# A change to a kernel

A Trainium2 kernel in raw Bass for eight cores. Each change is traced through the code before it is run; then its result is given, and at the end why.

## The inputs

From the reference program:

~~~python
kernel_name = 'mk_sandwich_d1_jaxref_1024_57324f'
def setup_inputs(seed: int = 0):
    np.random.seed(seed)
    _w = jnp.asarray
    def _L0_attn_setup():
        import jax, jax.numpy as jnp
        import numpy as np
        EMBED_DIM = 1024
        EXPAND_RATIO = 128
        B, N = (4, 2048)
        def _rmsnorm(x, w, eps=1e-06):
            return x * jax.lax.rsqrt(jnp.mean(x * x, axis=-1, keepdims=True) + eps) * w
        def _gla_scan(q, k, v, g):
            b, n, h, d = q.shape
            qs, ks_, vs, gs = (jnp.moveaxis(t, 1, 0) for t in (q, k, v, g))
            S0 = jnp.zeros((b, h, d, d), dtype=q.dtype)
            def step(S, inp):
                q_t, k_t, v_t, g_t = inp
                S = jnp.exp(g_t)[..., :, None] * S + k_t[..., :, None] * v_t[..., None, :]
                o_t = jnp.einsum('bhk,bhkv->bhv', q_t, S)
                return (S, o_t)
            _, outs = jax.lax.scan(step, S0, (qs, ks_, vs, gs))
            return jnp.moveaxis(outs, 0, 1)
        key = jax.random.key(seed)
        ks = jax.random.split(key, 6)
        std = 0.02
        d = EMBED_DIM
        return {'x': jax.random.normal(ks[0], (B, N, d), dtype=jnp.float32), 'Wq': jax.random.normal(ks[1], (d, d), dtype=jnp.float32) * std, 'Wk': jax.random.normal(ks[2], (d, d), dtype=jnp.float32) * std, 'Wv': jax.random.normal(ks[3], (d, d), dtype=jnp.float32) * std, 'Wo': jax.random.normal(ks[4], (d, d), dtype=jnp.float32) * std, 'norm_w': jnp.ones((d,), dtype=jnp.float32)}
    _L0_attn_in = _L0_attn_setup()
    def _L0_ffn_setup():
        import jax, jax.numpy as jnp
        import numpy as np
        DIM = 1024
        def _reference_tuple_inner(x, W_r, W_k, W_v, mu_r, mu_k):
            B, T, C = x.shape
            x_prev = jnp.concatenate([jnp.zeros((B, 1, C), x.dtype), x[:, :-1, :]], axis=1)
            xr = mu_r * x + (1.0 - mu_r) * x_prev
            xk = mu_k * x + (1.0 - mu_k) * x_prev
            r = jax.nn.sigmoid(jnp.einsum('btc,dc->btd', xr, W_r))
            k = jnp.einsum('btc,dc->btd', xk, W_k)
            k_act = jnp.square(jax.nn.relu(k))
            out = r * jnp.einsum('btc,dc->btd', k_act, W_v)
            new_state = x[:, -1, :]
            return (out, new_state)
        key = jax.random.key(seed)
        ks = jax.random.split(key, 6)
        B, T, C = (8, 2048, DIM)
        x = jax.random.normal(ks[0], (B, T, C), dtype=jnp.float32)
        s = 1.0 / np.sqrt(C)
        W_r = jax.random.uniform(ks[1], (C, C), jnp.float32, -s, s)
        W_k = jax.random.uniform(ks[2], (C, C), jnp.float32, -s, s)
        W_v = jax.random.uniform(ks[3], (C, C), jnp.float32, -s, s)
        mu_r = jax.random.uniform(ks[4], (C,), jnp.float32)
        mu_k = jax.random.uniform(ks[5], (C,), jnp.float32)
        return {'x': x, 'W_r': W_r, 'W_k': W_k, 'W_v': W_v, 'mu_r': mu_r, 'mu_k': mu_k}
    _L0_ffn_in = _L0_ffn_setup()
    _d = {
        "L0_attn_x": _L0_attn_in["x"],
        "L0_attn_Wq": _L0_attn_in["Wq"],
        "L0_attn_Wk": _L0_attn_in["Wk"],
        "L0_attn_Wv": _L0_attn_in["Wv"],
        "L0_attn_Wo": _L0_attn_in["Wo"],
        "L0_attn_norm_w": _L0_attn_in["norm_w"],
        "L0_ffn_W_r": _L0_ffn_in["W_r"],
        "L0_ffn_W_k": _L0_ffn_in["W_k"],
        "L0_ffn_W_v": _L0_ffn_in["W_v"],
        "L0_ffn_mu_r": _L0_ffn_in["mu_r"],
        "L0_ffn_mu_k": _L0_ffn_in["mu_k"],
    }
    _x0 = _d["L0_attn_x"]
    _d["L0_attn_x"] = jax.random.normal(jax.random.fold_in(jax.random.key(seed), 1), (2, 16384, 1024), dtype=_x0.dtype)
    del _x0
    return _d
~~~

## The kernel

This version passes the check below. Parts that the changes do not touch are left out, as marked.

~~~python
import numpy as np
import concourse.bass as bass
import concourse.mybir as mybir
from concourse.bass_utils import run_bass_kernel_spmd
from contextlib import ExitStack
F32 = mybir.dt.float32
BF16 = mybir.dt.bfloat16
AF = mybir.ActivationFunctionType
ALU = mybir.AluOpType
D = 1024
NCH = 8
H = 8
HD = 128
CH = 128
TILE = 256
# ... lines 16 to 20 left out
class Bld:
    ENGS = ("sync", "vector", "scalar", "gpsimd", "tensor")
    def __init__(self, nc, ctx, sem_names):
        self.nc = nc
        self.block = ctx.enter_context(nc.Block())
        self.sem = {}
        self.cnt = {}
        for name in sem_names:
            self.sem[name] = ctx.enter_context(nc.semaphore(name))
            self.cnt[name] = 0
        self.q = {e: [] for e in self.ENGS}
    def op(self, eng, fn, wait=(), inc=(), nop=False):
        wmax = {}
        for s, v in wait:
            if v > 0:
                wmax[s] = max(v, wmax.get(s, 0))
        waits = tuple((self.sem[s], v) for s, v in wmax.items())
        ev = None
        incs = []
        for s, k in inc:
            self.cnt[s] += k
            incs.append((self.sem[s], k))
            ev = (s, self.cnt[s])
        def closure(e, fn=fn, waits=waits, incs=tuple(incs), nop=nop):
            for sem, v in waits:
                e.wait_ge(sem, v)
# ... lines 47 to 49 left out
            for sem, k in incs:
                ins.then_inc(sem, k)
        self.q[eng].append(closure)
        return ev
    def wait(self, eng, *evs):
# ... lines 55 to 58 left out
        waits = tuple((self.sem[s], v) for s, v in wmax.items())
        def closure(e, waits=waits):
            for sem, v in waits:
                e.wait_ge(sem, v)
# ... lines 63 to 73 left out
    def ev(self, s):
        return (s, self.cnt[s])
def build_program(tok, warm):
# ... lines 77 to 81 left out
    w_in = {nm: nc.dram_tensor(nm, [D, D], F32, kind="ExternalInput").ap()
            for nm in ("wqT", "wkT", "wvT", "woT", "wrT", "wk2T", "wv2T")}
    nwv = nc.dram_tensor("nwv", [128, NCH], F32, kind="ExternalInput").ap()
    murv = nc.dram_tensor("murv", [128, NCH], F32, kind="ExternalInput").ap()
    mukv = nc.dram_tensor("mukv", [128, NCH], F32, kind="ExternalInput").ap()
    identv = nc.dram_tensor("identv", [128, 128], F32, kind="ExternalInput").ap()
    mask4v = nc.dram_tensor("mask4v", [128, 512], BF16, kind="ExternalInput").ap()
    outN = nc.dram_tensor("outN", [tok - warm, D], F32, kind="ExternalOutput").ap()
    oh_scr = nc.dram_tensor("oh_scr", [nt * 128, NCH * TILE], BF16).ap()
    ol_scr = nc.dram_tensor("ol_scr", [nt * 128, NCH * TILE], BF16).ap()
    xNc = xN.rearrange("(n p) d -> p n d", p=128)
    outNc = outN.rearrange("(n p) d -> p n d", p=128)
# ... lines 94 to 101 stand in the diff
    mask4 = sb(ctx, "mask4", [128, 512], BF16)
    onescb = sb(ctx, "onescb", [128, 1], BF16)
    ident = sb(ctx, "ident", [128, 128], F32)
    nw = sb(ctx, "nw", [128, NCH], F32)
    mur = sb(ctx, "mur", [128, NCH], F32)
    muk = sb(ctx, "muk", [128, NCH], F32)
    b_p44 = sb(ctx, "b_p44", [128, 1], F32)
    b_m44 = sb(ctx, "b_m44", [128, 1], F32)
    mhalf = sb(ctx, "mhalf", [128, 1], F32)
    rrc = sb(ctx, "rrc", [128, ncol], F32)
# ... lines 112 to 119 left out
    wst = sb(ctx, "wst", [128, 2, D], F32)
    ring = [ctx.enter_context(nc.psum_tensor(f"ps{i}", [128, 512], F32)) for i in range(8)]
    def vop(fn, *waits, nop=False):
        return op("vector", fn, wait=[("V", C["V"])] + list(waits), inc=[("V", 1)], nop=nop)
    def sop(fn, *waits):
        return op("scalar", fn, wait=[("S", C["S"])] + list(waits), inc=[("S", 1)])
    def gop(fn, *waits):
        return op("gpsimd", fn, wait=[("G", C["G"])] + list(waits), inc=[("G", 1)])
    def dma(out, in_, sem, *waits):
        return op("sync", lambda e: e.dma_start(out=out, in_=in_), wait=waits, inc=[(sem, 16)])
    for t, val in ((onescb, 1.0), (b_p44, MSH), (b_m44, -MSH), (mhalf, -0.5)):
        vop(lambda e, t=t, val=val: e.memset(t[:], val), nop=True)
    ev_set = ev("V")
    ring_free = [[] for _ in ring]
    ring_n = [0]
    def take():
# ... lines 136 to 176 stand in the diff
        i, bank = take()
        hs = slice(half * 512, (half + 1) * 512)
        wv = list(waits) + ring_free[i]
        for ci in range(NCH):
            for n, (xo, wo) in enumerate(((xh, wh), (xh, wl), (xl, wh))):
                first, last = ci == 0 and n == 0, ci == NCH - 1 and n == 2
                op("tensor", lambda e, xo=xo, wo=wo, ci=ci, first=first, last=last: e.matmul(
                    bank[:], xo[:, ci, js], wo[:, ci, hs], start=first, stop=last),
                   wait=wv if first else (), inc=[("T", 1)] if last else ())
        return i, bank, ev("T")
    def feat_job(wh, wl, xh, xl, i2, ts, *waits):
        i, bank = take()
        wv = list(waits) + ring_free[i]
        for k in range(2):
            ds = slice((2 * i2 + k) * 128, (2 * i2 + k + 1) * 128)
            os = slice(k * TILE + ts.start, k * TILE + ts.stop)
            for ci in range(NCH):
                for n, (wo, xo) in enumerate(((wh, xh), (wh, xl), (wl, xh))):
                    first = k == 0 and ci == 0 and n == 0
                    last = k == 1 and ci == NCH - 1 and n == 2
                    op("tensor", lambda e, xo=xo, wo=wo, ci=ci, os=os, ds=ds, first=first,
                       last=last: e.matmul(bank[:, os], wo[:, ci, ds], xo[:, ci, ts],
                                           start=first, stop=last),
                       wait=wv if first else (), inc=[("T", 1)] if last else ())
        return i, bank[:].rearrange("p (k n) -> p k n", n=TILE)[:, :, ts], ev("T")
    def abreast(jobs, evs, between={}):
        got = [take() for _ in jobs]
        for ci in range(NCH):
            if ci in between:
                between[ci]()
            for (parts, waits), (i, bank) in zip(jobs, got):
                for k, (cs, (sh, sl), (mh, ml)) in enumerate(parts):
                    for n, (so, mo) in enumerate(((sh, mh), (sh, ml), (sl, mh))):
                        first = ci == 0 and k == 0 and n == 0
                        last = ci == NCH - 1 and k == len(parts) - 1 and n == 2
                        wv = waits + ring_free[i] if first else []
                        if k == 0 and n == 0:
                            wv = wv + [evs(ci)]
                        op("tensor", lambda e, cs=cs, so=so, mo=mo, ci=ci, bank=bank,
                           first=first, last=last: e.matmul(bank[:, cs], so(ci), mo(ci),
                                                            start=first, stop=last),
                           wait=wv, inc=[("T", 1)] if last else ())
                if ci == NCH - 1:
                    yield i, bank, ev("T")
# ... lines 221 to 223 left out
    def norm_cols(k, halves, waits, col=None):
        for h, src in enumerate(halves):
            vop(lambda e, src=src, h=h: e.bn_stats(st6[:, k, 6 * h:6 * h + 6], src), *waits[h])
# ... lines 227 to 233 left out
        else:
            ev1 = vop(lambda e: e.tensor_scalar(v1[:, k:k + 1], mv[:, k, 1:2],
                                                rr2c[:, col:col + 1], EPS_LN,
                                                ALU.mult, ALU.add), *v1_free[k])
            evp = gop(lambda e: e.tensor_tensor(rs[:, k:k + 1], v1[:, k:k + 1], mhalf[:],
                                                ALU.pow), ev1, *rs_free[k])
            v1_free[k] = [evp]
            evp = vop(lambda e: e.tensor_tensor(aa[:, k:k + 1], rs[:, k:k + 1],
                                                rrc[:, col:col + 1], ALU.mult),
                      evp, *ab_free[k])
            rs_free[k] = [evp]
# ... lines 245 to 254 stand in the diff
    for i in (odd, even):
        lnh[i] = sb(ctxA, f"lnh{i}", [128, NCH, TILE], BF16)
        lnl[i] = sb(ctxA, f"lnl{i}", [128, NCH, TILE], BF16)
    kf = sb(ctxA, "kf", [128, H, TILE], F32)
    qs = sb(ctxA, "qs", [128, H, TILE], F32)
    ebq = sb(ctxA, "ebq", [128, H, CH], F32)
    ebk = sb(ctxA, "ebk", [128, H, CH], F32)
    gb = sb(ctxA, "gb", [128, H, TILE], F32)
    pl = sb(ctxA, "pl", [128, H], F32)
    qt_h = sb(ctxA, "qt_h", [128, 2, H, CH], BF16)
    qt_l = sb(ctxA, "qt_l", [128, 2, H, CH], BF16)
    kt_h = sb(ctxA, "kt_h", [128, 2, H, CH], BF16)
# ... lines 267 to 277 stand in the diff
        qs0 = sb(early, "qs0", [128, H, CH], F32)
# ... lines 279 to 286 stand in the diff
    Ax_l = sb(ctxA, "Ax_l", [128, 2, 512], BF16)
    os_h = sb(ctxA, "os_h", [128, H, TILE], BF16)
    os_l = sb(ctxA, "os_l", [128, H, TILE], BF16)
    osq = sb(ctxA, "osq", [128, H * CH], BF16)
    at = {"xt": [], "lnT": [[], []], "kf": [], "qs": [], "gb": [], "ebq": [], "ebk": [], "pl": [],
          "qt": [[], []], "kt": [[], []], "kx": [[], [], []], "vt": [[], [], []], "A": [],
          "Ax": [], "os": [], "osq": [], "rv": [[], []]}
    ck = {}
    def half_of(p):
        return (1,) if p == 0 else (0, 1)
    def span_of(p):
        return slice(128, 256) if p == 0 else slice(0, TILE)
# ... lines 299 to 302 left out
    def ln_of(p, j=None):
        if p == 0:
            return lnh0, lnl0, slice(0, CH)
        js = slice(0, TILE) if j is None else slice(j * CH, (j + 1) * CH)
# ... lines 307 to 314 left out
    ln_ab = {}
# ... lines 316 to 320 left out
    def ln_apply(p):
        for j in half_of(p):
            xj = x_of(p, j)
            k = j if p else 4
            evn = sop(lambda e, k=k, xj=xj: e.activation(
                out=xj, in_=xj, func=AF.Identity, scale=aa[:, k:k + 1],
                bias=bb[:, k:k + 1]), ln_ab[p, j])
            ab_free[k] = [evn]
            ln_ab[p, j] = evn
    def turn_x(p, js=None, banks=None):
        for j in js or half_of(p):
            xj = x_of(p, j)
            dh, dl, js = ln_of(p, j)
            free = at["lnT"][p % 2] if p else []
            for g in range(2):
                i, bank = (banks[g], ring[banks[g]]) if banks else take()
                for b in range(4):
                    c = 4 * g + b
# ... lines 339 to 345 stand in the diff
                evh = sop(lambda e, g=g, js=js, dh=dh, b3=b3: e.activation(
                    out=dh[:, 4 * g:4 * g + 4, js], in_=b3, func=AF.Copy), evt, *free)
                evl = vop(lambda e, g=g, js=js, dh=dh, dl=dl, b3=b3: e.tensor_tensor(
                    dl[:, 4 * g:4 * g + 4, js], b3, dh[:, 4 * g:4 * g + 4, js],
                    ALU.subtract), evh)
                ring_free[i] = [evl]
        if p == 0:
            at["kf0"] = [evt]
        else:
            at["xt"] = [evt]
        ck[p] = dict(lnT=evl)
    def put_k(p, i, bank, evt, blocks):
        kp, _, _, fs = own(p)
# ... lines 359 to 361 left out
        ring_free[i] = [ck[p]["kf"]]
    def put_q(p, i, bank, evt, blocks):
        _, qp, _, fs = own(p)
        ck[p]["q"] = sop(lambda e: e.activation(out=qp[:, blocks, fs], in_=bank,
                                                func=AF.Silu), evt, *at["qs"])
        ring_free[i] = [ck[p]["q"]]
    def put_v(p, j, half, i, bank, evt):
        sl = (2 * p - 1 + j) % 3
        h4 = slice(4 * half, 4 * half + 4)
        b3 = bank[:].rearrange("p (h d) -> p h d", d=HD)
        evh = sop(lambda e: e.activation(out=vt_h[:, sl, h4, :], in_=b3, func=AF.Copy),
                  evt, *at["vt"][sl])
        evl = vop(lambda e: e.tensor_tensor(vt_l[:, sl, h4, :], b3, vt_h[:, sl, h4, :],
                                            ALU.subtract), evh)
        ring_free[i] = [evl]
        ck[p][f"v{j}"] = evl
        if p:
            at["lnT"][p % 2] = [evt]
# ... lines 380 to 386 stand in the diff
        evg = sop(lambda e: e.activation(out=gp[:, :, fs], in_=kp[:, :, fs], func=AF.Sigmoid),
                  *at["gb"])
        ck[p]["k"] = gop(lambda e: e.tensor_scalar(
            out=kp[:, :, fs], in0=kp[:, :, fs], scalar1=-1.0, scalar2=1.0, op0=ALU.mult,
            op1=ALU.add), evg)
# ... lines 392 to 402 stand in the diff
            evb = op("vector", lambda e, h=h: e.tensor_tensor_scan(
                gp[:, h, js], gp[:, h, js], gp[:, h, js], 0.0, ALU.add, ALU.bypass),
                wait=[("V", C["V"]), ck[p]["g"]] if h == 0 else (), inc=[("V", 1)], nop=True)
        ck[p][f"b{j}"] = evb
    def prep_qk(p, j):
        n = 2 * p - 1 + j
        kp, qp, gp, js = own(p, j)
        sl = n % 2
        c, evb = ck[p], ck[p][f"b{j}"]
        ev_eq = sop(lambda e: e.activation(out=ebq[:], in_=gp[:, :, js], func=AF.Exp,
# ... lines 413 to 451 left out
    def gla_scores(p, j):
        n = 2 * p - 1 + j
        sl, sx = n % 2, (n - 1) % 3
        c = ck[p]
        got = []
        for g4 in range(2):
            i, bank = take()
            for m in range(12):
# ... lines 460 to 462 left out
                op("tensor", lambda e, ko=ko, qo=qo, h=h, cs=cs, m=m, bank=bank: e.matmul(
                    bank[:, cs], ko[:, sl, h, :], qo[:, sl, h, :], start=m == 0, stop=m == 11),
                   wait=[c[f"kt{j}"], c[f"qt{j}"]] + ring_free[i] if m == 0 else (),
# ... lines 466 to 472 left out
        for g4, (i, bank, evh) in enumerate(got):
# ... lines 474 to 478 left out
        if n > 0:
            bp, bj = before(p, j)
            ev_kx = ck[bp][f"kx{bj}"]
            for g4 in range(2):
                i, bank = take()
                for m in range(12):
# ... lines 485 to 487 left out
                    op("tensor", lambda e, ko=ko, qo=qo, h=h, cs=cs, m=m, bank=bank: e.matmul(
                        bank[:, cs], ko[:, sx, h, :], qo[:, sl, h, :], start=m == 0,
                        stop=m == 11),
                       wait=[ev_kx] + ring_free[i] if m == 0 else (),
# ... lines 492 to 502 left out
    def gla_out(p, j):
        n = 2 * p - 1 + j
        js = slice(j * 128, (j + 1) * 128)
        c = ck[p]
        s0, s1 = n % 3, (n - 1) % 3
        for g4 in range(2):
# ... lines 509 to 514 left out
            for k, (sv, pairs, waits) in enumerate(parts):
                for m in range(12):
# ... lines 517 to 520 left out
                    op("tensor", lambda e, vo=vo, ao=ao, sv=sv, h=h, cs=cs, g4=g4, first=first,
                       last=last, bank=bank: e.matmul(
                           bank[:, cs], vo[:, sv, h, :], ao[:, g4, cs], start=first, stop=last),
                       wait=waits + (ring_free[i] if first else []) if m == 0 else (),
# ... lines 525 to 540 left out
    def gla_rms(p, j):
        n = 2 * p - 1 + j
        i, bank = take()
        for h in range(H):
            op("tensor", lambda e, h=h: e.matmul(
                bank[:, 0:1], osq[:, h * 128:(h + 1) * 128], onescb[:], start=h == 0,
                stop=h == H - 1),
               wait=[ck[p][f"sq{j}"], ev_set] + ring_free[i] if h == 0 else (),
               inc=[("T", 1)] if h == H - 1 else ())
        evt = ev("T")
        at["osq"] = [evt]
        ev1 = vop(lambda e: e.tensor_scalar(rv[:, j:j + 1], bank[:, 0:1], INV_D, EPS_RMS,
                                            ALU.mult, ALU.add), evt, *at["rv"][j])
        ring_free[i] = [ev1]
        evp = gop(lambda e: e.tensor_tensor(rrc[:, n:n + 1], rv[:, j:j + 1], mhalf[:], ALU.pow),
                  ev1, ev_set)
        at["rv"][j] = [evp]
        rr_ev[n] = gop(lambda e: e.tensor_tensor(rr2c[:, n:n + 1], rrc[:, n:n + 1],
                                                 rrc[:, n:n + 1], ALU.mult))
        c = ck[p]
        c["rms"] = evt
    o_ev = {}
    def store_o(p):
        ts = span_of(p)
        evo = ck[p]["o1"]
# ... lines 566 to 593 stand in the diff
        return [(slice(n * w, (n + 1) * w),
                 tuple(lambda ci, t=t, b=b: t[:, ci, b * 128:(b + 1) * 128] for t in (wh, wl)),
                 tuple(lambda ci, t=t: t[:, ci, ts] for t in (xh, xl)))
                for n, b in enumerate(blocks)], [ck[p]["lnT"]]
    def in_bank(bank, p):
        return bank[:].rearrange("p (k n) -> p k n", n=CH if p == 0 else TILE)
    wide = [(0, range(0, 4)), (0, range(4, 8))] + [(1, range(b, b + 2)) for b in (0, 2, 4, 6)]
# ... lines 601 to 643 stand in the diff
    scan(1, 0)
    prep_qk(0, 1)
    v_job(1, 0, 0)
    prep_x(0, 1)
    prep_qk(1, 0)
    v_job(1, 0, 1)
    prep_x(1, 0)
    scan(1, 1)
    v_job(1, 1, 0)
    v_job(1, 1, 1)
# ... lines 654 to 660 stand in the diff
        if p == 2:
            gla_out(0, 1)
        gate(p)
        gla_scores(p - 1, 0)
        if p == 2:
            gla_rms(0, 1)
            store_o(0)
        q_job(p, 0)
        q_job(p, 1)
# ... lines 670 to 682 left out
        gla_rms(p - 1, 1)
        store_o(p - 1)
        prep(p, 0)
        v_job(p, 0, 1)
        v_job(p, 1, 0)
        prep(p, 1)
        v_job(p, 1, 1)
        bld.flush()
    ctxA.close()
# ... lines 692 to 704 stand in the diff
    xk_h = sbB("xk_h", [128, NCH, TILE], BF16)
    xk_l = sbB("xk_l", [128, NCH, TILE], BF16)
    lnd = sbB("lnd", [128, 2, D], F32)
    x2_1 = sbB("x2_1", [128, 2, D], F32)
    xm = sbB("xm", [128, 2, D], F32)
    ln2T = sbB("ln2T", [128, NCH, TILE + 1], F32)
    xr_h = sbB("xr_h", [128, NCH, TILE], BF16)
    xr_l = sbB("xr_l", [128, NCH, TILE], BF16)
# ... lines 713 to 734 stand in the diff
                        col=2 * q - 1 + j)
        evx = sop(lambda e: e.activation(out=xb[:, j, :], in_=xb[:, j, :], func=AF.Identity,
                                         bias=bb[:, j:j + 1]), evb, bt["x2_ld"][q % 2])
        for h, (i, bank, _) in enumerate(got):
            hs = slice(h * 512, (h + 1) * 512)
            evv = vop(lambda e, hs=hs, bank=bank: e.scalar_tensor_tensor(
                xb[:, j, hs], bank[:], aa[:, j:j + 1], xb[:, j, hs], ALU.mult, ALU.add), evx)
            ring_free[i] = [evv]
        ab_free[j] = [evv]
        k = 2 + j
        evb = norm_cols(k, [xb[:, j, 0:512], xb[:, j, 512:1024]], [[], []])
        evn = sop(lambda e: e.activation(out=lnd[:, j, :], in_=xb[:, j, :], func=AF.Identity,
                                         scale=aa[:, k:k + 1], bias=bb[:, k:k + 1]),
                  evb, *bt["mixed"])
        ab_free[k] = [evn]
        bt["ln2"][j] = evn
# ... lines 751 to 753 left out
    def turn_chunk(j):
        for g in range(2):
            i, bank = take()
            for b in range(4):
                c = 4 * g + b
                op("tensor", lambda e, b=b, c=c, bank=bank: e.transpose(
                    bank[:, b * 128:(b + 1) * 128], lnd[:, j, c * 128:(c + 1) * 128], ident[:]),
                   wait=[bt["ln2"][j]] + ring_free[i] if b == 0 else (),
# ... lines 762 to 764 left out
            evs = sop(lambda e, g=g, bank=bank: e.activation(
# ... lines 766 to 773 left out
    def mix(mu, dst_h, dst_l, free):
        for g in range(2):
            m4 = xm[:, g, :].rearrange("p (c n) -> p c n", n=TILE)
            for b in range(4):
                c = 4 * g + b
                evm = vop(lambda e, b=b, c=c, m4=m4: e.scalar_tensor_tensor(
                    m4[:, b, :], dmix[:, c, :], mu[:, c:c + 1], ln2T[:, c, 0:TILE],
                    ALU.mult, ALU.add), *bt["xm"][g], ev_c)
            evh = sop(lambda e, g=g, m4=m4: e.activation(
                out=dst_h[:, 4 * g:4 * g + 4, :], in_=m4, func=AF.Copy), evm, *free)
            evl = vop(lambda e, g=g, m4=m4: e.tensor_tensor(
                dst_l[:, 4 * g:4 * g + 4, :], m4, dst_h[:, 4 * g:4 * g + 4, :], ALU.subtract),
                evh)
            bt["xm"][g] = [evl]
        bt["mixed"] = [evl]
        return evl
    def wk2_tile(q):
# ... lines 791 to 800 stand in the diff
                      evt, *bt["xm"][i2 % 2])
            ring_free[i] = [evr]
            evq = vop(lambda e, kr=kr: e.tensor_tensor(kr, kr, kr, ALU.mult), evr)
            cs = slice(2 * i2, 2 * i2 + 2)
            evh = sop(lambda e, cs=cs, kr=kr: e.activation(out=kc_h[:, cs, :], in_=kr,
                                                           func=AF.Copy), evq, *bt["kc_mm"])
            bt["xm"][i2 % 2] = [vop(lambda e, cs=cs, kr=kr: e.tensor_tensor(
                kc_l[:, cs, :], kr, kc_h[:, cs, :], ALU.subtract), evh)]
        bt["kc"] = ev("V")
        bt["xk_mm"] = [evt]
    def wr_tile(q):
# ... lines 812 to 819 stand in the diff
                    evt, *bt["rf"][j])
                ring_free[i] = [evs]
        bt["xr_mm"] = [evt]
        bt["r"] = evs
# ... lines 824 to 830 stand in the diff
            hs = slice(h * 512, (h + 1) * 512)
            ring_free[i] = [vop(lambda e, hs=hs, bank=bank: e.tensor_tensor(
                rf[:, j, hs], bank[:], rf[:, j, hs], ALU.mult), evt, bt["r"])]
        k = 4 + j
        evb = norm_cols(k, [rf[:, j, 0:512], rf[:, j, 512:1024]], [[], []])
        evx = sop(lambda e: e.activation(out=xb[:, j, :], in_=xb[:, j, :], func=AF.Identity,
                                         bias=bb[:, k:k + 1]), evb)
        evv = vop(lambda e: e.scalar_tensor_tensor(
            xb[:, j, :], rf[:, j, :], aa[:, k:k + 1], xb[:, j, :], ALU.mult, ALU.add), evx)
        ab_free[k] = [evv]
# ... lines 841 to 888 stand in the diff
    bt["mixed"] = [c["used"]["kf"]]
    bt["x2_free"][1] = [c["used"]["qs"]]
# ... lines 891 to 949 stand in the diff
        if more:
            carry()
            turn_chunk(0)
            turn_chunk(1)
            diff()
            bt["xk"] = mix(muk, xk_h, xk_l, bt["xk_mm"])
        wv2_chunk(q, 0)
        if more:
            bt["xr"] = mix(mur, xr_h, xr_l, bt["xr_mm"])
# ... lines 959 to 962 left out
    bld.wait("sync", ev("SB0"), ev("SB1"), ev("SO"))
# ... lines 964 to 967 left out
_WARM = 128
_SLICE = 4096
def _consts():
    import ml_dtypes
    tri = np.triu(np.ones((128, 128), dtype=np.float32))
    mask4 = np.tile(tri, (1, 4)).astype(ml_dtypes.bfloat16)
# ... lines 974 to 992 left out
def kernel(L0_attn_x, L0_attn_Wq, L0_attn_Wk, L0_attn_Wv, L0_attn_Wo, L0_attn_norm_w,
           L0_ffn_W_r, L0_ffn_W_k, L0_ffn_W_v, L0_ffn_mu_r, L0_ffn_mu_k):
    x = np.asarray(L0_attn_x, dtype=np.float32)
    B, N, _ = x.shape
# ... lines 997 to 1000 left out
    for core in range(8):
# ... lines 1002 to 1014 left out
    for core in range(8):
# ... lines 1016 to 1018 left out
~~~

## The check

Each version is built for the chip and then run in the instruction-level simulator with its race detector on. The run must end, and the outputs must be finite and agree with the reference within bounds. A version can fail by a data race, a semaphore race, a deadlock, NaN or inf, wrong values, a read of memory that it has not written, or a refusal by the build. The simulator fills memory that was never written with NaN and refuses most reads of bytes that still belong to an earlier tile.

## Change 1, to the kernel above

~~~diff
--- before.py
+++ after.py
@@ -94,8 +94,9 @@
     def o_dram(scr, p):
         return scr[p * 128:(p + 1) * 128, :].rearrange("p (c n) -> p c n", n=TILE)
     ctx = ExitStack()
-    bld = Bld(nc, ctx, ["LC", "LX", "LX0", "LX1", "LO", "SO", "SB0", "SB1", "LS0", "LS1", "LS2", "LS3",
-                        "V", "S", "G", "T"])
+    sets = {"wk": 0, "wq": 1, "wv": 2, "wo": 0, "wk2": 1, "wr": 2, "wv2": 0}
+    bld = Bld(nc, ctx, ["LC", "LI", "LX", "LX0", "LX1", "LO0", "LO1", "SO", "SB0", "SB1",
+                        "V", "S", "G", "T"] + [f"W{i}{ci}" for i in range(3) for ci in range(NCH)])
     op, ev, C = bld.op, bld.ev, bld.cnt
     def sb(stack, name, shape, dt):
         return stack.enter_context(nc.sbuf_tensor(name, shape, dt))
@@ -136,41 +137,44 @@
         i = ring_n[0] % len(ring)
         ring_n[0] += 1
         return i, ring[i]
-    slots = [wst[:, i, :] for i in range(2)]
-    slot_ev = [[] for _ in range(4)]
-    n_stage = [0]
-    def stager(src_ap, dst_h, dst_l, home, done, scale_nw=False):
-        srcc = src_ap.rearrange("(c p) n -> p c n", p=128)
-        def load(ci):
-            i = n_stage[0] % len(slots)
-            n_stage[0] += 1
-            return i, dma(slots[i], srcc[:, ci, :], f"LS{i}", *slot_ev[i])
-        def split(ci, i, evl):
-            sl = slots[i]
-            if scale_nw:
-                evh = sop(lambda e: e.activation(out=dst_h[:, ci, :], in_=sl, func=AF.Identity,
-                                                 scale=nw[:, ci:ci + 1]), evl, ev_c, *home)
-                done[0] = vop(lambda e: e.scalar_tensor_tensor(
-                    dst_l[:, ci, :], sl, nw[:, ci:ci + 1], dst_h[:, ci, :], ALU.mult,
-                    ALU.subtract), evh)
+    W, W32 = {}, {}
+    land, split_ev = {}, {}
+    wst_free = [[], []]
+    def home(stack, nm):
+        with ExitStack() as raw:
+            W32[nm] = sb(raw, nm + "_f", [128, NCH, D], F32)
+        W[nm] = sb(stack, nm, [128, NCH, 2, D], BF16)
+    def pair(nm):
+        return W[nm][:, :, 0, :], W[nm][:, :, 1, :]
+    def place(nm, ci):
+        return W32[nm][:, ci + 2, :] if ci + 2 < NCH else wst[:, ci + 2 - NCH, :]
+    def fetch(nm, cis, *free):
+        srcc = w_in[nm + "T"].rearrange("(c p) n -> p c n", p=128)
+        for ci in cis:
+            w = wst_free[ci + 2 - NCH] if ci + 2 >= NCH else []
+            land[nm, ci] = dma(place(nm, ci), srcc[:, ci, :], f"W{sets[nm]}{ci}", *free, *w)
+    def split(nm, *cis, free=()):
+        wh, wl = pair(nm)
+        for ci in cis:
+            sl = place(nm, ci)
+            w = [land[nm, ci]] + ([split_ev[nm, ci - 2]] if ci >= 2 else list(free))
+            if nm == "wo":
+                evh = sop(lambda e, ci=ci, sl=sl: e.activation(
+                    out=wh[:, ci, :], in_=sl, func=AF.Identity, scale=nw[:, ci:ci + 1]),
+                    ev_c, *w)
+                evl = vop(lambda e, ci=ci, sl=sl: e.scalar_tensor_tensor(
+                    wl[:, ci, :], sl, nw[:, ci:ci + 1], wh[:, ci, :], ALU.mult, ALU.subtract),
+                    evh)
             else:
-                evh = sop(lambda e: e.activation(out=dst_h[:, ci, :], in_=sl, func=AF.Copy),
-                          evl, *home)
-                done[0] = vop(lambda e: e.tensor_tensor(
-                    dst_l[:, ci, :], sl, dst_h[:, ci, :], ALU.subtract), evh)
-            slot_ev[i] = [done[0]]
-        for ci in range(NCH):
-            i, evl = load(ci)
-            yield
-            split(ci, i, evl)
-    def run(gens, n):
-        for _ in range(n):
-            while gens:
-                try:
-                    next(gens[0])
-                    break
-                except StopIteration:
-                    gens.pop(0)
+                evh = sop(lambda e, ci=ci, sl=sl: e.activation(out=wh[:, ci, :], in_=sl,
+                                                               func=AF.Copy), *w)
+                evl = vop(lambda e, ci=ci, sl=sl: e.tensor_tensor(
+                    wl[:, ci, :], sl, wh[:, ci, :], ALU.subtract), evh)
+            split_ev[nm, ci] = evl
+            if ci + 2 >= NCH:
+                wst_free[ci + 2 - NCH] = [evl]
+    def whole(nm):
+        return split_ev[nm, NCH - 1]
     def chunk(j):
         return slice(j * CH, (j + 1) * CH)
     def tok_job(xh, xl, js, wh, wl, half, *waits):
@@ -245,10 +249,8 @@
         return vop(lambda e: e.tensor_scalar(bb[:, k:k + 1], mv[:, k, 0:1], aa[:, k:k + 1], -1.0,
                                              ALU.mult, ALU.mult), evp, *ab_free[k])
     ctxA = ExitStack()
-    wA = {}
     for nm in ("wk", "wq", "wv"):
-        wA[nm + "h"] = sb(ctxA, nm + "h", [128, NCH, D], BF16)
-        wA[nm + "l"] = sb(ctxA, nm + "l", [128, NCH, D], BF16)
+        home(ctxA, nm)
     xt = sb(ctxA, "xt", [128, 2, D], F32)
     odd, even = (nt - 2) % 2, (nt - 1) % 2
     lnh, lnl = [None, None], [None, None]
@@ -267,11 +269,9 @@
     kt_l = sb(ctxA, "kt_l", [128, 2, H, CH], BF16)
     vt_h = sb(ctxA, "vt_h", [128, 3, H, HD], BF16)
     vt_l = sb(ctxA, "vt_l", [128, 3, H, HD], BF16)
+    kx_h = sb(ctxA, "kx_h", [128, 3, H, CH], BF16)
+    kx_l = sb(ctxA, "kx_l", [128, 3, H, CH], BF16)
     with ExitStack() as early:
-        sb(early, "kx_h0", [128, H, CH], BF16)
-        slots.append(sb(early, "wst2", [128, D], F32)[:])
-        sb(early, "kx_l0", [128, H, CH], BF16)
-        slots.append(sb(early, "wst3", [128, D], F32)[:])
         with ExitStack() as first:
             xt0 = sb(first, "xt0", [128, 1, D], F32)
         kf0 = sb(early, "kf0", [128, H, CH], F32)
@@ -279,8 +279,6 @@
         gb0 = sb(early, "gb0", [128, H, CH], F32)
         lnh0 = sb(early, "lnh_0", [128, NCH, CH], BF16)
         lnl0 = sb(early, "lnl_0", [128, NCH, CH], BF16)
-    kx_h = sb(ctxA, "kx_h", [128, 3, H, CH], BF16)
-    kx_l = sb(ctxA, "kx_l", [128, 3, H, CH], BF16)
     A_h = sb(ctxA, "A_h", [128, 2, 512], BF16)
     A_l = sb(ctxA, "A_l", [128, 2, 512], BF16)
     Ax_h = sb(ctxA, "Ax_h", [128, 2, 512], BF16)
@@ -339,7 +337,7 @@
                     op("tensor", lambda e, b=b, c=c, xj=xj, bank=bank: e.transpose(
                         bank[:, b * 128:(b + 1) * 128], xj[:, c * 128:(c + 1) * 128],
                         ident[:]),
-                       wait=[ln_ab[p, j], ev_c] + ring_free[i] if b == 0 else (),
+                       wait=[ln_ab[p, j], ev_id] + ring_free[i] if b == 0 else (),
                        inc=[("T", 1)] if b == 3 else ())
                 evt = ev("T")
                 b3 = bank[:].rearrange("p (c n) -> p c n", n=128)
@@ -380,7 +378,7 @@
     def k_tile(p):
         xh, xl, ts = ln_of(p)
         for i2 in range(4):
-            got = feat_job(wA["wkh"], wA["wkl"], xh, xl, i2, ts, ck[p]["lnT"])
+            got = feat_job(*pair("wk"), xh, xl, i2, ts, ck[p]["lnT"])
             put_k(p, *got, slice(2 * i2, 2 * i2 + 2))
     def gate(p):
         kp, _, gp, fs = own(p)
@@ -392,11 +390,11 @@
         ck[p]["g"] = sop(lambda e: e.activation(out=gp[:, :, fs], in_=gp[:, :, fs], func=AF.Ln))
     def q_job(p, i2):
         xh, xl, ts = ln_of(p)
-        got = feat_job(wA["wqh"], wA["wql"], xh, xl, i2, ts)
+        got = feat_job(*pair("wq"), xh, xl, i2, ts)
         put_q(p, *got, slice(2 * i2, 2 * i2 + 2))
     def v_job(p, j, half, *waits):
         xh, xl, js = ln_of(p, j)
-        put_v(p, j, half, *tok_job(xh, xl, js, wA["wvh"], wA["wvl"], half, *waits))
+        put_v(p, j, half, *tok_job(xh, xl, js, *pair("wv"), half, *waits))
     def scan(p, j):
         _, _, gp, js = own(p, j)
         for h in range(H):
@@ -566,28 +564,6 @@
         dma(o_dram(oh_scr, p)[:, :, ts], os_h[:, :, ts], "SO", evo)
         at["os"] = [dma(o_dram(ol_scr, p)[:, :, ts], os_l[:, :, ts], "SO", evo)]
         o_ev[p] = at["os"][0]
-    split_ev = {nm: {} for nm in ("wk", "wq", "wv")}
-    order = [(nm, ci) for nm in ("wk", "wq", "wv") for ci in range(NCH)]
-    landed = {}
-    def fetch():
-        if not order:
-            return
-        nm, ci = order.pop(0)
-        i = n_stage[0] % len(slots)
-        n_stage[0] += 1
-        srcc = w_in[nm + "T"].rearrange("(c p) n -> p c n", p=128)
-        landed[nm, ci] = i, dma(slots[i], srcc[:, ci, :], f"LS{i}", *slot_ev[i])
-    def split(nm, *cis):
-        for ci in cis:
-            i, evl = landed[nm, ci]
-            wh, wl = wA[nm + "h"], wA[nm + "l"]
-            sl = slots[i]
-            evh = sop(lambda e, ci=ci, sl=sl: e.activation(out=wh[:, ci, :], in_=sl,
-                                                           func=AF.Copy), evl)
-            split_ev[nm][ci] = vop(lambda e, ci=ci, sl=sl: e.tensor_tensor(
-                wl[:, ci, :], sl, wh[:, ci, :], ALU.subtract), evh)
-            slot_ev[i] = [split_ev[nm][ci]]
-            fetch()
     def feat_parts(p, blocks, wh, wl):
         xh, xl, ts = ln_of(p)
         w = ts.stop - ts.start
@@ -601,43 +577,44 @@
     load_x(0)
     ln_stats(0)
     load_x(1)
-    for dst, src in ((ident, identv), (mask4, mask4v), (nw, nwv), (mur, murv), (muk, mukv)):
+    ev_id = dma(ident[:], identv, "LI")
+    fetch("wk", range(6))
+    for dst, src in ((mask4, mask4v), (nw, nwv), (mur, murv), (muk, mukv)):
         dma(dst[:], src, "LC")
     ev_c = ev("LC")
-    for _ in range(len(slots)):
-        fetch()
+    fetch("wk", range(6, 8))
     ln_stats(1)
     ln_apply(0)
     ln_apply(1)
     turn_x(0)
     turn_x(1)
-    split("wk", 0, 1, 2)
     load_x(2)
-    split("wk", 3, 4, 5, 6, 7)
-    split("wq", 0, 1, 2)
+    fetch("wq", range(6))
+    fetch("wv", range(6))
+    split("wk", *range(8))
+    fetch("wq", range(6, 8))
+    split("wq", *range(8))
     ln_stats(2)
-    split("wq", 3)
+    split("wv", *range(6))
+    fetch("wv", range(6, 8))
     for (p, bl), (i, bank, evt) in zip(wide, abreast(
-            [feat_parts(p, bl, wA["wkh"], wA["wkl"]) for p, bl in wide],
-            lambda ci: split_ev["wk"][ci])):
+            [feat_parts(p, bl, *pair("wk")) for p, bl in wide], lambda ci: split_ev["wk", ci])):
         put_k(p, i, in_bank(bank, p), evt, slice(bl[0], bl[-1] + 1))
-    split("wq", 4, 5, 6, 7)
+    ln_apply(2)
     gate(0)
-    split("wv", 0)
-    gate(1)
-    ln_apply(2)
     spare = [(ring_n[0] + 6) % 8, (ring_n[0] + 7) % 8]
-    q_jobs = abreast([feat_parts(p, bl, wA["wqh"], wA["wql"]) for p, bl in wide],
-                     lambda ci: split_ev["wq"][ci], {4: lambda: turn_x(2, (0,), spare),
-                                                     6: lambda: turn_x(2, (1,), spare)})
-    q_jobs = list(q_jobs)
+    def turn_a():
+        turn_x(2, (0,), spare)
+        gate(1)
+    def turn_b():
+        turn_x(2, (1,), spare)
+        split("wv", 6, 7)
+    q_jobs = list(abreast([feat_parts(p, bl, *pair("wq")) for p, bl in wide],
+                          lambda ci: split_ev["wq", ci], {3: turn_a, 5: turn_b}))
     load_x(3)
-    split("wv", 1, 2, 3, 4, 5, 6, 7)
     for (p, bl), (i, bank, evt) in zip(wide, q_jobs):
         put_q(p, i, in_bank(bank, p), evt, slice(bl[0], bl[-1] + 1))
-    at["kx"][1] = at["kx"][2] = [ev for evs in slot_ev[2:] for ev in evs]
-    del slots[2:]
-    ev_wv = split_ev["wv"][NCH - 1]
+    ev_wv = whole("wv")
     v_job(0, 1, 0, ev_wv)
     scan(0, 1)
     v_job(0, 1, 1)
@@ -654,7 +631,6 @@
     gla_scores(0, 1)
     prep(1, 1)
     bld.flush()
-    ev_w = {}
     for p in range(2, nt - 1):
         k_tile(p)
         ln_stats(p + 1)
@@ -692,13 +668,9 @@
     ctxB = ExitStack()
     def sbB(name, shape, dt):
         return sb(ctxB, name, shape, dt)
-    wB = {}
-    def home_of(nm):
-        wB[nm + "h"] = sbB(nm + "h", [128, NCH, D], BF16)
-        wB[nm + "l"] = sbB(nm + "l", [128, NCH, D], BF16)
-    home_of("wo")
-    home_of("wk2")
-    home_of("wr")
+    home(ctxB, "wo")
+    home(ctxB, "wk2")
+    home(ctxB, "wr")
     o_h = sbB("o_h", [128, NCH, TILE], BF16)
     o_l = sbB("o_l", [128, NCH, TILE], BF16)
     x2_0 = sbB("x2_0", [128, 2, D], F32)
@@ -713,22 +685,25 @@
     kc_h = sbB("kc_h", [128, NCH, TILE], BF16)
     kc_l = sbB("kc_l", [128, NCH, TILE], BF16)
     rf = sbB("rf", [128, 2, D], F32)
-    home_of("wv2")
+    home(ctxB, "wv2")
     x2 = [x2_0, x2_1]
     dmix = lnd[:].rearrange("p a (c n) -> p (a c) n", n=TILE)
     bt = {"ln2": [None, None], "T_ev": [], "T_mm": [], "x2_ld": [None, None],
-          "x2_free": [None, None], "rf": [None, None], "xm": [None, None]}
-    def load_o(q, ts=None):
-        ts = ts or span_of(q)
-        dma(o_h[:, :, ts], o_dram(oh_scr, q)[:, :, ts], "LO", o_ev[q], *bt["o_mm"])
-        bt["o_ld"] = dma(o_l[:, :, ts], o_dram(ol_scr, q)[:, :, ts], "LO")
+          "x2_free": [None, None], "o_ld": [None, None], "rf": [None, None], "xm": [None, None]}
+    def load_o(q, js=None):
+        ts = span_of(q) if js is None else chunk(js[0])
+        sem = "LO1" if js == (1,) else "LO0"
+        dma(o_h[:, :, ts], o_dram(oh_scr, q)[:, :, ts], sem, o_ev[q], *bt["o_mm"])
+        evo = dma(o_l[:, :, ts], o_dram(ol_scr, q)[:, :, ts], sem)
+        for j in js or half_of(q):
+            bt["o_ld"][j] = evo
     def load_x2(q):
         b, js, n0 = q % 2, half_of(q), 0 if q == 0 else 2 * q - 1
         bt["x2_ld"][b] = dma(x2[b][:, js[0]:2, :], xNc[:, n0:n0 + len(js), :], f"LX{b}",
                              *bt["x2_free"][b])
     def wo_chunk(q, j):
         xb = x2[q % 2]
-        got = [tok_job(o_h, o_l, chunk(j), wB["woh"], wB["wol"], h, ev_w["wo"][0], bt["o_ld"])
+        got = [tok_job(o_h, o_l, chunk(j), *pair("wo"), h, whole("wo"), bt["o_ld"][j])
                for h in range(2)]
         bt["o_mm"] = [got[1][2]]
         evb = norm_cols(j, [g[1][:] for g in got], [[g[2], rr_ev[2 * q - 1 + j]] for g in got],
@@ -791,10 +766,8 @@
         ts = slice(0, TILE)
         for i2 in range(4):
             if q == 1:
-                run(gens, 2)
-                if i2 == 1:
-                    last_out()
-            i, bank, evt = feat_job(wB["wk2h"], wB["wk2l"], xk_h, xk_l, i2, ts, ev_w["wk2"][0],
+                split("wr", 2 * i2, 2 * i2 + 1, free=[evv])
+            i, bank, evt = feat_job(*pair("wk2"), xk_h, xk_l, i2, ts, whole("wk2"),
                                     bt["xk"])
             kr = xm[:, i2 % 2, 0:512].rearrange("p (c n) -> p c n", n=TILE)
             evr = sop(lambda e, kr=kr, bank=bank: e.activation(out=kr, in_=bank, func=AF.Relu),
@@ -812,8 +785,8 @@
         for j in range(2):
             for h in range(2):
                 if q == 1:
-                    run(gens, 2)
-                i, bank, evt = tok_job(xr_h, xr_l, chunk(j), wB["wrh"], wB["wrl"], h, ev_w["wr"][0],
+                    split("wv2", 4 * j + 2 * h, 4 * j + 2 * h + 1, free=evg)
+                i, bank, evt = tok_job(xr_h, xr_l, chunk(j), *pair("wr"), h, whole("wr"),
                                        bt["xr"])
                 evs = sop(lambda e, j=j, h=h, bank=bank: e.activation(
                     out=rf[:, j, h * 512:(h + 1) * 512], in_=bank[:], func=AF.Sigmoid),
@@ -824,7 +797,7 @@
     def wv2_chunk(q, j):
         b = q % 2
         xb = x2[b]
-        got = [tok_job(kc_h, kc_l, chunk(j), wB["wv2h"], wB["wv2l"], h, ev_w["wv2"][0], bt["kc"])
+        got = [tok_job(kc_h, kc_l, chunk(j), *pair("wv2"), h, whole("wv2"), bt["kc"])
                for h in range(2)]
         bt["kc_mm"] = [got[1][2]]
         for h, (i, bank, evt) in enumerate(got):
@@ -841,48 +814,39 @@
         bt["rf"][j] = [evv]
         bt["x2_free"][b] = [dma(outNc[:, 2 * q - 2 + j, :], xb[:, j, :], f"SB{b}", evv)]
     L = nt - 1
-    for nm in ("wo", "wk2", "wr", "wv2"):
-        ev_w[nm] = [None]
-    free = {nm: [] for nm in ev_w}
-    gens = [stager(w_in[nm + "T"], wB[nm + "h"], wB[nm + "l"], free[nm], ev_w[nm],
-                   scale_nw=nm == "wo") for nm in ("wo", "wk2", "wr", "wv2")]
     bt["o_mm"] = at["xt"]
     bt["x2_free"][0] = at["lnT"][odd]
-    slots.append(x2_0[:, 0, :])
-    slot_ev[2] = at["lnT"][odd]
     k_tile(L)
-    free["wo"].append(ev("T"))
+    evk = ev("T")
     load_o(0)
-    load_o(1, slice(0, CH))
+    load_o(1, (0,))
     load_x2(0)
-    run(gens, 3)
+    fetch("wo", range(8), evk)
     gate(L)
-    run(gens, 1)
     gla_scores(L - 1, 0)
-    run(gens, 1)
+    split("wo", 0, 1, free=[evk])
     q_job(L, 0)
     q_job(L, 1)
-    run(gens, 1)
+    split("wo", 2, 3)
     scan(L, 0)
     gla_out(L - 1, 0)
     gla_scores(L - 1, 1)
-    run(gens, 1)
+    split("wo", 4, 5)
     q_job(L, 2)
     q_job(L, 3)
-    free["wk2"].append(ev("T"))
-    run(gens, 1)
+    evq = ev("T")
+    split("wo", 6)
     scan(L, 1)
     gla_rms(L - 1, 0)
     gla_out(L - 1, 1)
+    fetch("wk2", range(6), evq)
+    split("wo", 7)
     prep_qk(L, 0)
-    run(gens, 1)
     v_job(L, 0, 0)
     gla_rms(L - 1, 1)
     prep_x(L, 0)
     store_o(L - 1)
-    run(gens, 1)
     prep_qk(L, 1)
-    run(gens, 1)
     v_job(L, 0, 1)
     prep_x(L, 1)
     c = ck[L]
@@ -891,59 +855,58 @@
     bt["xm"] = [[c["qt1"], c["kx1"]]] * 2
     bt["T_ev"] = [c["used"]["gb"]] + at["pl"]
     load_x2(1)
+    fetch("wk2", range(6, 8), evq)
     op("vector", lambda e: e.memset(ln2T[:], 0.0), wait=[("V", C["V"])] + bt["T_ev"],
        inc=[("V", 1)], nop=True)
     bt["carry"] = ev("V")
-    run(gens, 1)
     wo_chunk(0, 1)
     bt["x2_free"][0] = [bt["ln2"][1]]
-    load_o(1, slice(CH, TILE))
-    run(gens, 1)
+    load_o(1, (1,))
+    load_x2(2)
+    split("wk2", 0, free=[evq])
+    v_job(L, 1, 0)
     wo_chunk(1, 0)
-    gla_scores(L, 0)
-    run(gens, 1)
+    split("wk2", 1)
     turn_chunk(1)
     carry()
     bt["mixed"] = bt["T_mm"]
     wo_chunk(1, 1)
     load_o(2)
-    run(gens, 1)
-    v_job(L, 1, 0)
     v_job(L, 1, 1)
-    free["wr"].append(ev("T"))
-    bt["xk_mm"] = [ev("T")]
-    run(gens, 1)
+    evv = ev("T")
+    fetch("wr", range(6), evv)
+    bt["xk_mm"] = [evv]
+    gla_scores(L, 0)
     gla_out(L, 0)
-    run(gens, 1)
+    split("wk2", 2)
+    gla_scores(L, 1)
+    bt["xr_mm"] = bt["kc_mm"] = [ev("T")]
     turn_chunk(0)
     turn_chunk(1)
     diff()
-    gla_scores(L, 1)
-    bt["xr_mm"] = bt["kc_mm"] = [ev("T")]
     bt["xk"] = mix(muk, xk_h, xk_l, bt["xk_mm"])
-    run(gens, 2)
-    del slots[2:]
-    bt["x2_free"][0] = bt["x2_free"][0] + slot_ev[2]
-    load_x2(2)
-    def last_out():
-        gla_rms(L, 0)
-        gla_out(L, 1)
-        gla_rms(L, 1)
-        store_o(L)
-        free["wv2"] += [ck[L]["rms"], o_ev[L]]
-        bt["rf"] = [[ck[L]["rms"]]] * 2
-        bt["xr"] = mix(mur, xr_h, xr_l, bt["xr_mm"])
+    split("wk2", 3)
+    bt["xr"] = mix(mur, xr_h, xr_l, bt["xr_mm"])
+    split("wk2", 4, 5)
+    wo_chunk(2, 0)
+    gla_rms(L, 0)
+    gla_out(L, 1)
+    split("wk2", 6, 7)
+    wo_chunk(2, 1)
+    fetch("wr", range(6, 8), evv)
+    gla_rms(L, 1)
+    store_o(L)
+    evg = [ck[L]["rms"], o_ev[L]]
+    bt["rf"] = [[ck[L]["rms"]]] * 2
+    fetch("wv2", range(8), *evg)
+    load_o(3)
     bld.flush()
     for q in range(1, nt):
         more = q + 1 < nt
         wk2_tile(q)
-        if more:
+        if more and q > 1:
             wo_chunk(q + 1, 0)
-            if q == 1:
-                run(gens, 3)
             wo_chunk(q + 1, 1)
-            if q == 1:
-                run(gens, 2)
             if q + 2 < nt:
                 load_o(q + 2)
         wr_tile(q)
~~~

### Trace

1. The diff in order.
- Semaphores: LS0-3 go, LI and W{0..2}{0..7} come, and LO becomes LO0/LO1.
- `stager`/`run` become `home`/`place`/`fetch`/`split`/`whole`. The weight homes become [128,8,2,1024] BF16 with an fp32 view `W32` over the same bytes.
- wA/wB become `pair(...)`. kx_h/kx_l move ahead of the `early` scope, and wst2/wst3 go.
- `turn_x` waits on `ev_id`.
- The prologue is re-ordered, with gate(1) and split wv 6,7 inside `abreast`.
- `load_o` takes a tuple js, and `bt["o_ld"]` is kept per half.
- wk2_tile and wr_tile split wr and wv2 at q == 1.
- The phase change is re-ordered, with all wv2 fetches before the loop.

2. Home geometry. The fp32 view has 8 × 4096 = 32768 bytes per partition, and the BF16 home has 8 × 2 × 2048 = 32768 bytes at the same stack position. `place` puts chunk ci in row ci+2, and chunks 6 and 7 in wst rows 0 and 1. Split ci writes home row ci, which holds the staging of chunk ci-2. Does it overwrite staging still being read? The line `[split_ev[nm, ci - 2]] if ci >= 2` waits for that subtract. Rows 0 and 1 hold no staging and use `free`.

3. Space. Before, `early` began with 2+4+2+4 = 12 KiB of kx stand-ins and staging. Now kx_h+kx_l, 6+6 KiB, precede it. kf0 and the rest keep the same offsets, so the dropped `at["kx"][1]` waits guarded only wst2/wst3. Growth is nil.

4. W semaphores. W06 serves wk 6, wo 6 and wv2 6, with values 16, 32, 48. The wo 6 fetch needs wst_free from split wv 6, which follows split wk 6 on the scalar queue and its V chain, so 16 was consumed before 32 is started. W16 serves wq and wk2; W26 serves wv and wr. Their waits are on single outstanding DMAs.

5. wst in the prologue. wk 6,7 load with wst_free empty. wq 6,7 are fetched after `split("wk", *range(8))`, so they wait for wk's subtracts. wv 6,7 come after split wq. wv 6,7 are split in turn_b, before wo is fetched. wk2 6,7 are fetched after split wo 6 and 7. Each of these is closed by `wst_free[ci + 2 - NCH] = [evl]`.

6. `ev_id` is one DMA on LI with value 16, and the transposes read only ident beyond x. The other constants still use `ev_c`, the total of LC (4 × 16 = 64). Waiting for the total leaves no ambiguity.

7. Can the prologue lock up? Sync holds wq 6,7 behind wk splits 6,7. Those need wk landings already ahead on that queue. No cycle appears in the printed lines.

8. `load_o` at the phase change. `load_o(0)`: js is None, so `sem = "LO1" if js == (1,) else "LO0"` gives LO0. Two DMAs bring LO0 to 32, and half_of(0) = (1,) sets o_ld[1] = (LO0, 32). Then `load_o(1, (0,))` also takes LO0: two more DMAs, total 64, and o_ld[0] = (LO0, 64). Are the second pair ordered behind the first? Their waits are o_ev[1] and bt["o_mm"], which is still at["xt"]; the second DMA has none of its own. Nothing waits on LO0 in between, and sync issue order is not completion order.

9. The consumer is wo_chunk(0, 1), through `bt["o_ld"][j]` with j = 1: LO0 ≥ 32. Four DMAs, worth 64, can be in flight. The value 32 can be made by the load of tile 1's first half, or by a mix, while tile 0's o_h or o_l is still landing. The Trainium skill's page "DMA: Bandwidth & Descriptors" states this: two DMAs in flight on one semaphore can satisfy a wait before the earlier one has landed. Does another wait of that job cover it? `whole("wo")` is a V event of weight splitting, and ring_free concerns PSUM. Neither follows from LO0. Before the change, bt["o_ld"] was a single latest value, so the same chunk waited for 64. Keeping `bt["o_ld"]` per half loses that wait.

10. Does SO have the same shape? The printed lines show two DMAs per store and `at["os"]` holding the latest count; the os writers that would use it are in left-out lines. This code is unaltered, and no finding is rested on it.

11. load_o(1, (1,)) goes to LO1 and waits o_mm of wo_chunk(0, 1). load_o(2) returns to LO0 behind o_mm of wo_chunk(1, 1). wo_chunk(1, 0) consumed 64 before that, so these later waits are sound. load_x2(2) waits ln2[1], which follows the use of x2_0's first load, so LX0 is also settled.

12. Home reuse: wo is fetched after evk, wk2 after evq (all q jobs), wr after evv (all v jobs), wv2 after rms and o_ev[L]. Those events come after the last tensor readers of the corresponding phase-A homes.

13. wst at the end. `split("wk2", 6, 7)` sets wst_free. `fetch("wr", range(6, 8), evv)` fills wst rows 0 and 1. Then `fetch("wv2", range(8), *evg)` runs before any split of wr, which is emitted only in wk2_tile(1), with chunks 6,7 at i2 = 3. wst_free therefore still names the wk2 splits. wv2 6 writes wst[:, 0, :] with no order against the scalar and vector reads of it in split wr 6. evg gives rms and the o store, neither of which follows split wr. This is a data race, and likely the wrong wr rows too.

14. Ranking. Two faults stand. The LO0 wait is met at wo_chunk(0, 1), well before the wv2 fetch and the wr splits of the loop. It is a wait at 32 with 64 units of unordered increments outstanding. The wst collision comes later and would be reported as a data race if the first were not caught. The forecast is a semaphore race first, with the data race as the nearest alternative.

Verdict before the run: it fails with a semaphore race (chance of passing: 3 in 100).

### Result

The version failed with a data race.

~~~text
RaceCondition: Single-core race (core 0)
READ(wst) without proper synchronization with prior op WRITE(wst) that updates W06 to 48, but this READ only waited on W06 >= 32. The prior op is SDMA packets on HWDGE queue of SP (qSPDynamicHW) engines 0,1,2,3,4,5,6,7,8,9,10,11,12,13,14,15 (#121 on engine 0).
Prior Instruction I-17995 :  SP DMACopy out=[dt.float32@wst_set:[[2048, 128], [1, 1024]]] in=[dt.float32@wv2T_set+786432:[[1024, 128], [1, 1024]]] queue=qSPDynamicHW mode=Copy oob_is_err=True cce_op=AluOpType.bypass single_packet=False ant_dge_precooked=True  update:S[W06]+=16
Current Instruction I-20452 : ACT Activation out=[dt.bfloat16@wr_set+12288:[[16384, 128], [1, 1024]]] in=[dt.float32@wst_set:[[2048, 128], [1, 1024]], 0, 1, 0] func=ActivationFunctionType.Copy  update:S[S]++1
~~~

## Trying a fix

Step 13 found this fault. Offset 786432 is wv2 chunk 6, raising W06 to 48; `wr_set+12288` is wr chunk 6; W06 >= 32 came from wo. The fetch of wv2 6 and 7 must follow `split("wr", 6, 7)`, whose subtracts set `wst_free`.

~~~diff
--- before.py
+++ after.py
@@ -899,5 +899,5 @@
     evg = [ck[L]["rms"], o_ev[L]]
     bt["rf"] = [[ck[L]["rms"]]] * 2
-    fetch("wv2", range(8), *evg)
+    fetch("wv2", range(6), *evg)
     load_o(3)
     bld.flush()
@@ -905,4 +905,6 @@
         more = q + 1 < nt
         wk2_tile(q)
+        if q == 1:
+            fetch("wv2", range(6, 8))
         if more and q > 1:
             wo_chunk(q + 1, 0)
~~~

After `wk2_tile(1)`, `wst_free` names the wr subtracts, so both late loads follow every read of wr's staging, and wr_tile(1) still finds both landings recorded before it splits wv2 6 and 7. The totals of W06 and W07 stay 48. Sync waits only on wr loads already ahead of it, so no cycle arises. The LO0 wait of step 9 came earlier and was not reported; a later hidden fault remains the chief risk. Chance of passing: 83 in 100.

The patched version passed the check.

The run confirms that loading wv2 6 and 7 after `wk2_tile(1)` closes the reported race and that no other fault shows; the patched version was not run on a chip. The patch cures the fault, giving up the early fetch of those two chunks. `wr_tile`, before its first `split("wv2", ...)`, would also serve. The forecast's "Sync waits only on wr loads" is false: sync waits on `wst_free`, the wr splits' vector subtracts. Nor does each late load follow every read of wr's staging: it follows the reads of its own row of `wst`, which is enough.

## Why change 1 failed

The rule is that a free event protects a shared slot only if it names the last reader of the contents about to be overwritten, or something that comes after that reader. `fetch` takes `wst_free` when it is emitted, and `split` renews it, so each reload must be emitted after the split of what the slot holds.

Before the change `stager` emitted each load, then its split, which renewed `slot_ev[i]`, before the next load.

A chip could be harmed: the code gives the load of wv2 6 no wait on the split of wr 6. wr 6 could be split from wv2 rows (not run).

The trace in hindsight. Step 13 reached the real cause, with the right lines, slot and missing wait; step 14 went wrong by counting two faults and ranking this one second. It put `load_o(0)` and `load_o(1, (0,))` on LO0 first, assuming the check would report a wait of 32 that four DMAs can meet.

The run reported nothing for that wait, though `wo_chunk(0, 1)` is emitted before the blamed split, and the patched version keeps those lines and passed. Step 9 was false in finding that no other wait of the job covers the loads. `whole("wo")` needs wo 7 landed, and that load is issued after both `load_o` calls on the same sync queue; all of them span 128 partitions and so use all 16 engines. By the skill's DMA page each engine's semaphore increment lands only after that engine's earlier writes, so the count of 32 alone is ambiguous but the job's waits together are not. For the same reason the load of tile 1's first half cannot make 32 by itself, as step 9 has it; only a mix can.

Following `whole("wo")` back to its loads would have decided the rank: the LO0 job has a wait that comes after them, while the two sides in step 13 share none.

Step 4's counts of 16, 32, 48 for W06 are correct.

To carry over. When loads into a shared staging slot are hoisted, check that the split reading the slot's previous contents is emitted before the next fetch takes its free event. A semaphore count that looks ambiguous leaves the data unguarded only where no other wait of the job covers the same loads.
